# A change to a kernel

A Trainium2 kernel in raw Bass. Each change is traced through the code before it is run; then its result is given, and at the end why.

## The inputs

From the reference program:

~~~python
kernel_name = 'mk_perceiver_d2_seqx_r4_6d7c9e'
~~~

The reference program's inputs, by name, type and shape:

~~~text
x: float32 [1, 128, 256]
ctx_1024: float32 [1, 12544, 256]
mask_BxSxS2_ff1: float32 [1, 128, 12544]
L0_xattn_Wq: float32 [256, 256]
L0_xattn_bq: float32 [256]
L0_xattn_Wk: float32 [256, 256]
L0_xattn_bk: float32 [256]
L0_xattn_Wv: float32 [256, 256]
L0_xattn_bv: float32 [256]
L0_attn_ln1_w: float32 [256]
L0_attn_ln1_b: float32 [256]
L0_attn_q_w: float32 [64, 256]
L0_attn_q_b: float32 [64]
L0_attn_k_w: float32 [64, 256]
L0_attn_k_b: float32 [64]
L0_attn_v_w: float32 [256, 256]
L0_attn_v_b: float32 [256]
L0_attn_o_w: float32 [256, 256]
L0_attn_o_b: float32 [256]
L0_attn_ln2_w: float32 [256]
L0_attn_ln2_b: float32 [256]
L0_attn_f1_w: float32 [1024, 256]
L0_attn_f1_b: float32 [1024]
L0_attn_f2_w: float32 [256, 1024]
L0_attn_f2_b: float32 [256]
L0_ffn_w_gate: float32 [1024, 256]
L0_ffn_w_up: float32 [1024, 256]
L0_ffn_w_down: float32 [256, 1024]
L1_xattn_Wq: float32 [256, 256]
L1_xattn_bq: float32 [256]
L1_xattn_Wk: float32 [256, 256]
L1_xattn_bk: float32 [256]
L1_xattn_Wv: float32 [256, 256]
L1_xattn_bv: float32 [256]
L1_xattn_Wo: float32 [256, 256]
L1_xattn_bo: float32 [256]
L1_attn_time_decay: float32 [256]
L1_attn_time_first: float32 [256]
L1_attn_time_mix: float32 [256]
L1_attn_combined_mix: float32 [256]
L1_attn_Wk: float32 [256, 256]
L1_attn_Wv: float32 [256, 256]
L1_attn_Wr: float32 [256, 256]
L1_attn_Wo: float32 [256, 256]
L1_ffn_w1: float32 [1024, 256]
L1_ffn_conv_w: float32 [1024, 1, 3]
L1_ffn_conv_b: float32 [1024]
L1_ffn_w2: float32 [256, 1024]
~~~

## The kernel

This version passes the check below. Parts that the changes do not touch are left out, as marked.

~~~python
from contextlib import ExitStack
import concourse.bass as bass
from concourse import mybir
ALU = mybir.AluOpType
ACT = mybir.ActivationFunctionType
F32 = mybir.dt.float32
BF16 = mybir.dt.bfloat16
AX_X = mybir.AxisListType.X
P = 128
D = 256
DC = D // P
H = 16
HD = D // H
# ... lines 14 to 17 left out
HALF = KB // 2
SLOTS = 2 * TILES
VW = 32
STACK = 6 * HD
ROWS = STACK + 1
FF = 1024
FC = FF // P
FEAT = 64
QKV = 2 * FEAT + D
ROUND = 12582912.0
LN_EPS = 1e-5
CREDIT = 2
RING = 4
START = 1
def perceiver(nc, a, out):
    with ExitStack() as ctx:
        def sb(name, shape, dt=F32):
            return ctx.enter_context(nc.sbuf_tensor(name, shape, dt))
        signals = {}
        def sig(name):
            if name not in signals:
                signals[name] = ctx.enter_context(nc.semaphore(name))
            return signals[name]
        ps_scores = ctx.enter_context(nc.psum_tensor("ps_scores", [P, 4, 512], F32))
        ps_max = ctx.enter_context(nc.psum_tensor("ps_max", [P, 2, 512], F32))
        ps_proj = ctx.enter_context(nc.psum_tensor("ps_proj", [P, 512], F32))
        ps_out = ctx.enter_context(nc.psum_tensor("ps_out", [P, 512], F32))
# ... lines 45 to 50 left out
        k_stack = [sb(f"k_stack{b}", [P, H, KB], BF16) for b in range(2)]
        values = [sb(f"values{b}", [P, TILES, H, VW]) for b in range(2)]
        probs = [sb(f"probs{b}", [P, 8 * P]) for b in range(RING)]
        q_stack = [sb(f"q_stack{b}", [P, H * P], BF16) for b in range(2)]
        q_high = sb("q_high", [P, DC, 2, P], BF16)
        unread = sb("unread", [P, 2, HALF], BF16)
        tile_max = sb("tile_max", [P, H, 2])
        block_max = sb("block_max", [P, H])
        run_max = sb("run_max", [P, H])
        new_max = sb("new_max", [P, H], BF16)
        neg_max = sb("neg_max", [P, H], BF16)
        neg_max_t = sb("neg_max_t", [H, P], BF16)
        max_step = [sb(f"max_step{b}", [P, H]) for b in range(2)]
        decay = [sb(f"decay{b}", [P, H]) for b in range(2)]
        out_t = sb("out_t", [P, 512])
        acc = sb("acc", [P, H, VW])
        rden = sb("rden", [P, H])
        ident = sb("ident", [P, P])
        ident16 = sb("ident16", [P, P], BF16)
        causal = sb("causal", [P, P])
        ones = sb("ones", [P, P])
        ones16 = sb("ones16", [P, H * KB // P], BF16)
# ... lines 73 to 80 left out
        tern = [sb(f"tern{n}", [P, 2 * FF], BF16) for n in range(5)]
# ... lines 82 to 88 left out
        def cut(r, sizes):
# ... lines 90 to 93 left out
            assert at <= H * KB // 2
            return got
        w_qkv, w_o, w_f1, w_f2, b_qkv, b_o, b_f2 = cut(0, [DC * QKV, DC * D, DC * FF, FC * D, QKV, D, D])
# ... lines 97 to 101 left out
        (a0, a1, z, feat, feat_e, feat_t, att, vone, gelu, big, bigq, bigt, tmp, tmp2, tmp3) = cut(
            1, [D, D, QKV, P, P, DC * P, P, D + 2, FF, FF, FF // 2, FF // 2, D, D, D])
# ... lines 104 to 110 left out
        hq, hqt = [x.bitcast(BF16) for x in cut(1, [FC * (P + 2) + 2 * FC * P, FF // 2, FF // 2])[1:]]
# ... lines 112 to 116 left out
        w_sum, w_mean, w_scale = small[:, 56:61], small[:, 61:66], small[:, 66:71]
        w_inv, minus_round = small[:, 71:76], small[:, 76:77]
        scratch = nc.dram_tensor("k_parts_dram", (2, P, 3, DC, KB), BF16, kind="Internal").ap()
        scratch_r = scratch.rearrange("b (h d) j c k -> b d j c h k", d=HD)
        W_NAMES = ["L0_ffn_w_gate", "L0_ffn_w_up", "L0_ffn_w_down", "L1_ffn_w1", "L1_ffn_w2"]
        W_AT = [(0, 0), (0, 2048), (0, 4096), (1, 0), (1, 2048)]
        def w_stage(n):
            r, at = W_AT[n]
            return room[r][:, at:at + 2 * FF]
        def blk(l, i, k):
            return i * 2 + (NB * l + k), k % 2, i + (NB // 2 * l + k // 2)
        step_row = probs[2][:, 0:P]
        VALUES_AT = {0: (0,), 1: (1,), 2: (2,), 4: (3,), 5: (4,), 6: (5,), 7: (6,)}
        KEYS_AT = {8: 0, 9: 1, 10: 2, 12: 3}
        HIGH_AT = {11: 0, 13: 1}
        SUMS_AT, MIDDLE_AT, CHAIN_AT, NEG_AT = 4, 2, 9, 11
        MAXIMA_AT, at = {}, 0
        for s, count in enumerate((4, 3, 2, 2, 3, 4, 3, 4, 3, 4)):
            MAXIMA_AT[s] = range(at, at + count)
# ... lines 136 to 142 stand in the diff
        def ring(n, s):
            return probs[(SLOTS * n + s) % RING]
        def max_of(j):
            p, o = j // 2, j % 2
            hp, half = p // 2, p % 2
            return 8 * (hp // 4) + 4 * (hp % 4 // 2) + hp % 2 + 2 * o, half
        block = ctx.enter_context(nc.Block())
        @block.sync
        def _(sp):
# ... lines 152 to 155 left out
            def load_ctx(l, i, k):
                m, b, e = blk(l, i, k)
                at = (i * 2 + k) % NB if isinstance(i, int) else i * 2 + k
                sp.dma_start(ctx_t[b][:, :, :], a["ctx_t"][:, at]).then_inc(sig(f"ctx_loaded{b}"), 16)
            def load_mask_n(i, k):
                m, b, e = blk(0, i, k)
                sp.dma_start(mask_n[b][:, :], a["mask_n"][:, i * 2 + k]).then_inc(sig(f"mask_n_loaded{b}"), 16)
# ... lines 163 to 165 left out
            def read_stack(l, i, k):
                m, b, e = blk(l, i, k)
                sp.wait_ge(sig(f"parts_stored{b}"), e * 32 + 32)
                for c in range(DC):
                    for j, part in enumerate((0, 0, 0, 1, 1, 2)):
                        sp.dma_start(k_stack[b][HD * j:HD * (j + 1), 8 * c:8 * c + 8, :],
# ... lines 172 to 185 left out
            def load_v_weights(l):
                sp.dma_start(wv[:, :, :], a[f"L{l}_xattn_Wv"]).then_inc(sig("v_weights"), 16)
            def ones_row(b):
                sp.dma_start(k_stack[b][STACK:ROWS, :, :].rearrange("o h k -> o (h k)").rearrange("o (p k) -> o p k", p=P),
                             ones16[:, :]).then_inc(sig("ones_row"), 16)
            for l in range(2):
                if l == 0:
# ... lines 193 to 204 stand in the diff
                    row(lnw[:, 1, :], "L0_attn_ln1_b", D)
                    col(b_f1, "L0_attn_f1_b")
                    col(conv_w, "L1_ffn_conv_w")
                    col(conv_b, "L1_ffn_conv_b")
                    col(t_decay, "L1_attn_time_decay")
                    col(t_first, "L1_attn_time_first")
# ... lines 211 to 217 left out
                    load_ctx(0, 0, 2)
                    sp.wait_ge(sig("qn_ready"), 1)
                    load_q_weights(1)
                    sp.wait_ge(sig("ones_made"), 1)
                    sp.wait_ge(sig("tern_done"), 3)
                    ones_row(0)
                    read_stack(0, 0, 0)
                    sp.wait_ge(sig("tern_done"), 5)
                    ones_row(1)
                    sp.wait_ge(sig("max_free"), 32 + CREDIT)
                    load_mask_n(0, 2)
# ... lines 229 to 233 left out
                def steady(i, n, prep, more):
# ... lines 235 to 248 left out
                    if more:
                        sp.wait_ge(sig("v_ready"), me * TILES + 2 * TILES)
                        sp.wait_ge(sig("k_ready"), me * 4 + 8)
                        load_ctx(l, i, n + 3)
                        if l == 0 and n < NB - 3:
                            sp.wait_ge(sig("max_free"), me * 32 + 64 + CREDIT)
                            load_mask_n(i, n + 3)
# ... lines 256 to 264 left out
                if l == 0:
                    load_v_weights(1)
# ... lines 267 to 284 left out
        def _(pool):
            nc.gpsimd.memset(ident[:, :], 0.0).then_inc(sig("pool_fill"), 1)
            nc.gpsimd.memset(ident16[:, :], 0.0).then_inc(sig("pool_fill"), 1)
            nc.gpsimd.memset(causal[:, :], 1.0).then_inc(sig("pool_fill"), 1)
            pool.wait_ge(sig("pool_fill"), 3)
            for t in (ident, ident16):
# ... lines 291 to 297 left out
            for b in range(2):
                nc.gpsimd.memset(values[b][:, :, :, HD:HD + 1], 1.0).then_inc(sig("values_filled"), 1)
# ... lines 300 to 307 left out
            def bias(i, k, which):
# ... lines 309 to 312 left out
                nc.gpsimd.tensor_scalar(t, t, 1.0, 10000.0, ALU.subtract, ALU.mult).then_inc(sig(f"bias_{which}"), 1)
            for l in range(2):
                def steady(i, n, prep, keys):
                    if l == 0 and n < NB - 2:
                        bias(i, n + 2, "n")
                    if prep:
                        low(l, i, n + 1)
                        if l == 0 and n < NB - 1:
                            bias(i, n + 1, "t")
                    if keys:
                        residual(l, i, n + 2)
                if l == 0:
                    bias(0, 0, "n")
                    residual(0, 0, 0)
                    low(0, 0, 0)
                    bias(0, 0, "t")
                    bias(0, 1, "n")
# ... lines 330 to 339 left out
        def _(act):
# ... lines 341 to 343 left out
            def turned(k, src, dst):
                act.wait_ge(sig("turned"), k + 1)
                nc.scalar.copy(dst, src).then_inc(sig("turned_copied"), 1)
            act.sem_inc(sig("exp_done"), CREDIT)
            act.sem_inc(sig("sums_copied"), START)
            def abs_sum(n):
                act.wait_ge(sig(f"tern_loaded{n}"), 16)
                if n:
                    act.wait_ge(sig("abs_sums"), n)
                nc.scalar.activation(probs[2][:, :].bitcast(BF16), w_stage(n), ACT.Abs,
                                     accum_out=w_sum[:, n:n + 1]).then_inc(sig("abs_sums"), 1)
# ... lines 355 to 368 stand in the diff
                    if j == 0 and not (l == 0 and isinstance(i, int) and 2 * i + k == 0):
                        act.wait_ge(sig("k_low"), m)
                    oc, half = j // 2, j % 2
                    cols = slice(HALF * half, HALF * (half + 1))
                    nc.scalar.activation(k_full[:, oc, cols], bank[:, 0:HALF], ACT.Identity,
                                         bias=bk[:, oc:oc + 1]).then_inc(sig("k_copied"), 1)
                def high(i, k, c):
# ... lines 376 to 380 left out
                    nc.scalar.copy(k_high[b][:, c, :], k_full[:, c, :]).then_inc(sig("k_high"), 1)
                def values_out(i, k, t, bank=ps_proj):
# ... lines 383 to 386 left out
                    nc.scalar.copy(values[b][:, t, :, 0:HD],
                                   bank[:, 0:D].rearrange("p (h d) -> p h d", h=H)).then_inc(sig("v_copied"), 1)
                def max_out(i, k):
# ... lines 390 to 395 left out
                    act.dma_start(q_stack[b][STACK:ROWS, :].rearrange("o (h q) -> o h q", h=H),
                                  neg_max_t[:, :]).then_inc(sig(f"max_row{b}"), 16)
                def sums_out(i, n):
# ... lines 399 to 401 left out
                    nc.scalar.copy(out_t[:, :], ps_out[:, :]).then_inc(sig("sums_copied"), 1)
                def steady(i, n, attend, prep, maxi, keys):
                    m, b, e = blk(l, i, n)
                    for s in range(SLOTS):
                        if attend and s == 2 and n > 0:
                            sums_out(i, n - 1)
                        if attend:
# ... lines 409 to 412 left out
                            else:
                                act.wait_ge(sig("pv_done"), m * SLOTS + s + 1)
                                act.wait_ge(sig("scores_ready"), m * SLOTS + s + 1)
                                src = ps_scores[:, 2 * (s % 2):2 * (s % 2) + 2, :].rearrange("p a n -> p (a n)")
# ... lines 417 to 419 left out
                        if prep and s in VALUES_AT:
                            for t in VALUES_AT[s]:
                                values_out(i, n + 1, t)
                        if keys and s in HIGH_AT:
                            high(i, n + 2, HIGH_AT[s])
# ... lines 425 to 445 stand in the diff
                        steady(i, n, True, True, True, True)
                steady(0, 11, True, True, True, True)
                steady(0, 12, True, True, True, l == 0)
                steady(0, 13, True, l == 0, False, l == 0)
                sums_out(0, 13)
                if l == 0:
                    ln_root(1)
                    ln_root(2)
                    turned(1, ps_max[:, 0, 0:D], xn_t[:, :, :].rearrange("p c t -> p (c t)"))
# ... lines 455 to 457 left out
                    nc.scalar.copy(feat_t[0:FEAT, :], ps_max[0:FEAT, 0, 0:D]).then_inc(sig("feat_t_ready"), 1)
                    turned(2, ps_max[:, 1, 0:D], xn_t[:, :, :].rearrange("p c t -> p (c t)"))
                    ln_root(3)
                    turned(3, ps_max[:, 0, 0:D], xn_t[:, :, :].rearrange("p c t -> p (c t)"))
                    for c in range(FC):
                        act.wait_ge(sig("f1_ready"), 4 * (c // 4) + 4)
                        nc.scalar.activation(three(gelu, FC)[:, c, :], ps_scores[:, c // 4, 128 * (c % 4):128 * (c % 4) + 128],
                                             ACT.Gelu, bias=b_f1[:, c:c + 1]).then_inc(sig("gelu_ready"), 1)
                    ln_root(4)
                    act.wait_ge(sig("xq_turned"), 1)
                    nc.scalar.copy(bigt.bitcast(BF16)[:, 0:D], ps_max[:, 0, :].bitcast(BF16)[:, 0:D]).then_inc(sig("xq_ready"), 1)
                    act.wait_ge(sig("gate_ready"), 1)
                    nc.scalar.activation(gelu, ps_scores[:, 0:2, :].rearrange("p a n -> p (a n)"), ACT.Silu,
                                         scale=stat[:, 20:21]).then_inc(sig("silu_ready"), 1)
                    act.wait_ge(sig("hq_turned"), 1)
                    nc.scalar.copy(bigt.bitcast(BF16), ps_max[:, 0, :].bitcast(BF16)).then_inc(sig("hq_ready"), 1)
            turned(5, ps_max[:, 0, 0:D], xn_t[:, :, :].rearrange("p c t -> p (c t)"))
            ln_root(6)
            act.wait_ge(sig("turned"), 7)
            nc.scalar.copy(three(rt)[:, :, 1:P + 1], ps_max[:, 1, 0:D].rearrange("p (c t) -> p c t", c=DC)).then_inc(sig("turned_copied"), 1)
# ... lines 478 to 480 left out
            nc.scalar.activation(num, ps_scores[:, 1, 0:D], ACT.Exp, scale=-1.0).then_inc(sig("r_exp"), 1)
# ... lines 482 to 485 left out
            nc.scalar.copy(xn_t[:, :, :].rearrange("p c t -> p (c t)").bitcast(BF16)[:, 0:D], ps_max[:, 0, :].bitcast(BF16)[:, 0:D]).then_inc(sig("gq_ready"), 1)
# ... lines 487 to 489 left out
            nc.scalar.copy(hqt, ps_max[:, 1, :].bitcast(BF16)).then_inc(sig("sq_ready"), 1)
        @block.vector
        def _(dve):
            links = [0]
            def link(ins):
                links[0] += 1
                ins.then_inc(sig("dve_link"), 1)
                dve.wait_ge(sig("dve_link"), links[0])
# ... lines 498 to 501 left out
            def ln(k, src, dst, then):
                link(v.bn_stats(stat[:, 0:6], src))
                link(v.bn_aggr(stat[:, 6:8], stat[:, 0:6]))
                v.tensor_scalar(stat[:, 8:9], stat[:, 7:8], LN_EPS, None, ALU.add).then_inc(sig("ln_var"), 1)
                dve.wait_ge(sig("ln_std"), k + 1)
                link(v.reciprocal(stat[:, 10:11], stat[:, 9:10]))
                ins = v.tensor_scalar(dst, src, stat[:, 6:7], stat[:, 10:11], ALU.subtract, ALU.mult)
# ... lines 509 to 512 left out
            def quant(src, width, dst, wn, at):
                link(v.tensor_reduce(stat[:, 12:13], src, AX_X, ALU.max, apply_absolute_value=True))
                link(v.tensor_scalar(stat[:, 13:14], stat[:, 12:13], 1e-5, None, ALU.max))
                link(v.reciprocal(stat[:, 14:15], stat[:, 13:14]))
                link(v.tensor_scalar(stat[:, 15:16], stat[:, 14:15], 127.0, None, ALU.mult))
                for n, w in enumerate(wn):
                    link(v.tensor_scalar(stat[:, at + n:at + n + 1], stat[:, 13:14], 1.0 / 127.0, w_inv[:, w:w + 1], ALU.mult, ALU.mult))
                link(v.tensor_scalar(tmp_big(width), src, stat[:, 15:16], ROUND, ALU.mult, ALU.add))
                link(v.tensor_scalar(tmp_big(width), tmp_big(width), ROUND, -128.0, ALU.subtract, ALU.max))
                return v.tensor_scalar(dst, tmp_big(width), 127.0, None, ALU.min)
            def tmp_big(width):
                return probs[0][:, 0:width]
            dve.sem_inc(sig("max_free"), CREDIT)
            dve.sem_inc(sig("acc_steps"), START)
            link(v.memset(ones[:, :], 1.0))
            v.memset(ones16[:, :], 1.0).then_inc(sig("ones_made"), 1)
            link(v.memset(minus_round, -ROUND))
            dve.wait_ge(sig("x_loaded"), 16)
# ... lines 531 to 536 stand in the diff
                qr = probs[0][:, D:2 * D]
                qn = probs[1][:, :].bitcast(BF16)[:, 0:6 * D].rearrange("p (h j d) -> p h j d", h=H, j=6)
                hd = lambda t: t.rearrange("p (h d) -> p h d", h=H)
# ... lines 540 to 557 stand in the diff
                    if not (l == 0 and isinstance(i, int) and 2 * i + k == 0):
                        m1, b1, e1 = blk(l, i, k - 1)
                        dve.wait_ge(sig(f"parts_stored{b1}"), e1 * 32 + 32)
                    v.tensor_copy(k_tail[:, 0], k_full[:, :, :]).then_inc(sig("k_middle"), 1)
                def maximum(i, k, j):
                    m, b, e = blk(l, i, k)
                    h, half = max_of(j)
                    if j == 0 and l == 0:
                        dve.wait_ge(sig("bias_n"), m + 1)
                    if j == 0 and not (l == 0 and isinstance(i, int) and 2 * i + k == 0):
                        dve.wait_ge(sig("max_chain"), m * 5)
                    dve.wait_ge(sig("max_ready"), m * 32 + j + 1)
                    if l == 0:
                        dve.wait_ge(sig("max_free"), m * 32 + j + 1)
                        dve.sem_inc(sig("max_started"), 1)
                        ins = v.tensor_tensor_reduce(unread[:, j % 2, :], ps_max[:, j % 2, 0:HALF], mask_n[b][:, HALF * half:HALF * (half + 1)],
                                                     1.0, -3e38, ALU.add, ALU.max, tile_max[:, h, half:half + 1])
                    else:
                        ins = v.tensor_reduce(tile_max[:, h, half:half + 1], ps_max[:, j % 2, 0:HALF], AX_X, ALU.max)
                    ins.then_inc(sig("max_free"), 1)
                def chain(i, k):
# ... lines 579 to 586 left out
                    v.tensor_scalar(neg_max[:, :], new_max[:, :], -1.0, None, ALU.mult).then_inc(c, 1)
# ... lines 588 to 590 left out
                def neg_out(i, k):
# ... lines 592 to 596 left out
                    v.tensor_copy(neg_max_t[:, :], ps_proj[0:H, :].bitcast(BF16)[:, 0:P]).then_inc(sig("neg_max_copied"), 1)
                def add_sums(i, n):
                    m, b, e = blk(l, i, n)
                    dve.wait_ge(sig("decay_ready"), m + 1)
                    v.tensor_tensor(acc[:, :, :], acc[:, :, :], decay[b][:, :].unsqueeze(2).to_broadcast([P, H, VW]),
                                    ALU.mult).then_inc(sig("acc_steps"), 1)
                    dve.wait_ge(sig("acc_steps"), m * 2 + 1 + START)
                    dve.wait_ge(sig("sums_turned"), m + 1 + START)
                    v.tensor_tensor(acc[:, :, :], acc[:, :, :], ps_proj[:, :].rearrange("p (h w) -> p h w", h=H),
                                    ALU.add).then_inc(sig("acc_steps"), 1)
                    dve.wait_ge(sig("acc_steps"), m * 2 + 2 + START)
                def steady(i, n, attend, prep, maxi, keys):
                    m, b, e = blk(l, i, n)
                    for s in range(SLOTS):
                        if attend and l == 0:
# ... lines 612 to 615 left out
                            v.tensor_tensor(ring(n, s)[:, :].rearrange("p (h q) -> p h q", h=8),
                                            ps_scores[:, 2 * (s % 2):2 * (s % 2) + 2, :].rearrange("p a (h q) -> p (a h) q", q=P),
                                            mask_t[b][:, s // 2, :].unsqueeze(1).to_broadcast([P, 8, P]),
                                            ALU.add).then_inc(sig("scores_biased"), 1)
                        if attend and s == SUMS_AT and n > 0:
                            add_sums(i, n - 1)
                        if prep and s == MIDDLE_AT:
                            middle(i, n + 1)
                        if maxi and s in MAXIMA_AT:
                            for j in MAXIMA_AT[s]:
                                maximum(i, n + 1, j)
                        if maxi and s == CHAIN_AT:
# ... lines 628 to 648 stand in the diff
                        steady(i, n, True, True, True, True)
                steady(0, 11, True, True, True, True)
                steady(0, 12, True, True, True, l == 0)
                steady(0, 13, True, l == 0, False, l == 0)
                add_sums(0, 13)
                link(v.reciprocal(rden[:, :], acc[:, :, HD]))
                link(v.tensor_tensor(hd(probs[1][:, 0:D]), acc[:, :, 0:HD], rden[:, :].unsqueeze(2).to_broadcast([P, H, HD]), ALU.mult))
                if l == 0:
                    x1, x2 = xs[1][:, :], xs[0][:, :]
                    link(v.tensor_tensor(probs[1][:, 0:D], probs[1][:, 0:D], bv[0][:, :], ALU.add))
                    out_(v.tensor_tensor(x1, probs[1][:, 0:D], x_in[:, :], ALU.add), "weights_free")
# ... lines 660 to 662 left out
                    link(v.tensor_tensor(xn[:, :], xn[:, :], lnw[:, 0, :], ALU.mult))
                    out_(v.tensor_tensor(xn[:, :], xn[:, :], lnw[:, 1, :], ALU.add), "ln1_applied")
                    dve.wait_ge(sig("mid_weights"), 16 * 9)
                    dve.wait_ge(sig("qkv_ready"), 1)
                    link(v.tensor_tensor(z, ps_proj[:, 0:QKV], b_qkv, ALU.add))
# ... lines 668 to 671 left out
                    out_(v.scalar_tensor_tensor(out=feat, in0=z[:, 0:P], scalar=0.0, in1=feat_e, op0=ALU.max, op1=ALU.add), "feat_ready")
                    dve.wait_ge(sig("att_ready"), 1)
                    dve.wait_ge(sig("idents"), 3)
                    out_(v.tensor_tensor(att, ps_proj[:, 0:P], causal[:, :], ALU.mult), "att_masked")
                    dve.wait_ge(sig("num_ready"), 1)
                    link(v.tensor_scalar(stat[:, 16:17], ps_out[:, D:D + 1], 1e-6, None, ALU.add))
                    link(v.reciprocal(stat[:, 17:18], stat[:, 16:17]))
                    out_(v.tensor_scalar(tmp, ps_out[:, 0:D], stat[:, 17:18], None, ALU.mult), "lin_ready")
                    dve.wait_ge(sig("o_ready"), 1)
                    link(v.tensor_tensor(a1, ps_proj[:, 0:D], b_o, ALU.add))
                    link(v.tensor_tensor(a1, a1, a0, ALU.add))
                    ln(3, a1, xn[:, :], None)
                    dve.wait_ge(sig("ln2_loaded"), 32)
                    link(v.tensor_tensor(xn[:, :], xn[:, :], lnw[:, 0, :], ALU.mult))
                    out_(v.tensor_tensor(xn[:, :], xn[:, :], lnw[:, 1, :], ALU.add), "ln2_applied")
                    dve.wait_ge(sig("f2_ready"), 1)
                    link(v.tensor_tensor(tmp, ps_proj[:, 0:D], b_f2, ALU.add))
                    link(v.tensor_tensor(tmp, tmp, a1, ALU.add))
                    link(v.tensor_tensor(x2, tmp, x1, ALU.add))
# ... lines 691 to 694 left out
                    link(v.scalar_tensor_tensor(out=big, in0=ps_scores[:, 2:4, :].rearrange("p a n -> p (a n)"), scalar=stat[:, 21:22],
                                                in1=gelu, op0=ALU.mult, op1=ALU.mult))
                    out_(quant(big, FF, bigq.bitcast(BF16), (2,), 22), "hq_made")
                    dve.wait_ge(sig("down_ready"), 1)
                    out_(v.scalar_tensor_tensor(out=xs[1][:, :], in0=ps_proj[:, 0:D], scalar=stat[:, 22:23], in1=x2,
                                                op0=ALU.mult, op1=ALU.add), "mid_free")
            out_(v.tensor_tensor(xn[:, :], probs[1][:, 0:D], bv[1][:, :], ALU.add), "ov_ready")
            x4, x5, x6 = xs[0][:, :], xs[1][:, :], xs[0][:, :]
            dve.wait_ge(sig("wo_ready"), 1)
            link(v.tensor_tensor(xn[:, :], ps_proj[:, 0:D], bo[:, :], ALU.add))
            link(v.tensor_tensor(x4, xn[:, :], xs[1][:, :], ALU.add))
# ... lines 706 to 710 left out
            v.tensor_scalar(one_mix, t_mix, -1.0, 1.0, ALU.mult, ALU.add)
            v.tensor_scalar(decay_t, t_decay, 1.0 / P, None, ALU.mult)
            v.tensor_scalar(first_t, t_first, 1.0 / P, None, ALU.mult)
# ... lines 714 to 716 left out
            for c in range(DC):
                now, before, after = r3[:, c, 1:P + 1], r3[:, c, 0:P], r3[:, c, 2:P + 2]
                link(v.tensor_scalar(xm3[:, c, :], now, t_mix[:, c:c + 1], None, ALU.mult))
                link(v.scalar_tensor_tensor(out=xm3[:, c, :], in0=before, scalar=one_mix[:, c:c + 1], in1=xm3[:, c, :], op0=ALU.mult, op1=ALU.add))
                ins = v.scalar_tensor_tensor(out=xm3[:, c, :], in0=(before, after)[c], scalar=c_mix[:, c:c + 1], in1=xm3[:, c, :],
                                             op0=ALU.mult, op1=ALU.add)
                ins.then_inc(sig("xm_ready"), 1)
            dve.wait_ge(sig("kvr_ready"), 1)
            out_(v.tensor_scalar(kk, ps_scores[:, 0, 0:D], 60.0, None, ALU.min), "k_min")
            dve.wait_ge(sig("k_exp"), 1)
            for c in range(DC):
                v.tensor_tensor_scan(pm3[:, c, 1:P + 1], decay_t[:, c:c + 1].to_broadcast([P, P]), kk3[:, c, :], -1e38, ALU.add, ALU.max)
                link(v.tensor_scalar(uk3[:, c, :], kk3[:, c, :], first_t[:, c:c + 1], None, ALU.add))
# ... lines 730 to 734 left out
            for c in range(DC):
                v.scalar_tensor_tensor(out=d4[:, 2, c], in0=pm3[:, c, 0:P], scalar=decay_t[:, c:c + 1], in1=pm3[:, c, 1:P + 1],
                                       op0=ALU.add, op1=ALU.subtract)
# ... lines 738 to 740 left out
            vps = ps_scores[:, 0, D:2 * D].rearrange("p (c t) -> p c t", c=DC)
            link(v.tensor_tensor(three(ev), vps, e4[:, 3], ALU.mult))
            for c in range(DC):
                v.tensor_tensor_scan(three(aa)[:, c, 1:P + 1], e4[:, 2, c], three(ev)[:, c, :], 0.0, ALU.mult, ALU.add)
                link(v.tensor_tensor_scan(three(bb)[:, c, 1:P + 1], e4[:, 2, c], e4[:, 3, c], 0.0, ALU.mult, ALU.add))
            link(v.tensor_tensor(three(den), three(bb)[:, :, 0:P], e4[:, 0], ALU.mult))
            link(v.tensor_tensor(three(den), three(den), e4[:, 1], ALU.add))
            link(v.scalar_tensor_tensor(out=den, in0=num, scalar=1.0, in1=den, op0=ALU.add, op1=ALU.mult))
            link(v.reciprocal(den, den))
            link(v.tensor_tensor(three(ev), vps, e4[:, 1], ALU.mult))
            link(v.tensor_tensor(three(num), three(aa)[:, :, 0:P], e4[:, 0], ALU.mult))
            link(v.tensor_tensor(num, num, ev, ALU.add))
            out_(v.tensor_tensor(num, num, den, ALU.mult), "wkv_ready")
            dve.wait_ge(sig("rwkv_ready"), 1)
            link(v.tensor_tensor(x5, ps_proj[:, 0:D], x4, ALU.add))
# ... lines 756 to 760 left out
            link(v.tensor_copy(step_row, ps_proj[:, 0:P]))
            dve.wait_ge(sig("w1_ready"), 1)
            link(v.tensor_tensor(hp[:, :, 1:P + 1], ps_scores[:, 0:2, :].rearrange("p a (c t) -> p (a c) t", t=P),
                                 step_row.unsqueeze(1).to_broadcast([P, FC, P]), ALU.mult))
            for c in range(FC):
                v.tensor_scalar(hc[:, c, :], hp[:, c, 1:P + 1], conv_w[:, c, 1:2], conv_b[:, c:c + 1], ALU.mult, ALU.add).then_inc(sig("conv_mid"), 1)
            dve.wait_ge(sig("conv_mid"), FC)
            for c in range(FC):
                v.scalar_tensor_tensor(out=hc[:, c, :], in0=hp[:, c, 0:P], scalar=conv_w[:, c, 0:1], in1=hc[:, c, :],
                                       op0=ALU.mult, op1=ALU.add).then_inc(sig("conv_mid"), 1)
            dve.wait_ge(sig("conv_mid"), 2 * FC)
            for c in range(FC):
                ins = v.scalar_tensor_tensor(out=hc[:, c, :], in0=hp[:, c, 2:P + 2], scalar=conv_w[:, c, 2:3], in1=hc[:, c, :],
                                             op0=ALU.mult, op1=ALU.add)
            ins.then_inc(sig("conv_done"), 1)
            dve.wait_ge(sig("hs_turned"), 1)
            out_(quant(ps_scores[:, 2:4, :].rearrange("p a n -> p (a n)"), FF, hq, (4,), 26), "sq_made")
            dve.wait_ge(sig("w2_ready"), 1)
            v.scalar_tensor_tensor(out=x6, in0=ps_proj[:, 0:D], scalar=stat[:, 26:27], in1=x5,
                                   op0=ALU.mult, op1=ALU.add).then_inc(sig("result"), 1)
        @block.tensor
        def _(pe):
            mm, tr = nc.tensor.matmul, nc.tensor.transpose
            def turn(src, dst):
                for c in range(DC):
                    last = tr(dst[:, P * c:P * (c + 1)], src[:, P * c:P * (c + 1)], ident[:, :])
                return last
            def project(dst, w, src=xn_t):
                for c in range(DC):
                    last = mm(dst, src[:, c, :], w[:, c, :], start=(c == 0), stop=(c == DC - 1))
                return last
            pe.sem_inc(sig("pv_done"), RING)
            pe.sem_inc(sig("sums_turned"), START)
            pe.wait_ge(sig("idents"), 3)
            for l in range(2):
                pe.wait_ge(sig("xn_ready"), l + 1)
                turn(xn, ps_max[:, 0, :]).then_inc(sig("turned"), 1)
# ... lines 798 to 816 stand in the diff
                        pe.wait_ge(sig("v_weights"), 16 * (1 if not isinstance(i, int) or l == 0 and 2 * i + k < NB else 2))
                        pe.wait_ge(sig(f"ctx_loaded{b}"), e * 16 + 16)
                    for c in range(DC):
                        last = mm(bank[:, 0:D], ctx_t[b][:, c, P * t:P * (t + 1)], wv[:, c, :], start=(c == 0), stop=(c == DC - 1))
                    last.then_inc(sig("v_ready"), 1)
                def keys_in(i, k, j, bank=ps_proj):
                    m, b, e = blk(l, i, k)
                    oc, half = j // 2, j % 2
                    if j == 0:
                        pe.wait_ge(sig("k_weights"), 32 * (1 if not isinstance(i, int) or l == 0 and 2 * i + k < NB else 2))
                        pe.wait_ge(sig(f"ctx_loaded{b}"), e * 16 + 16)
                    for c in range(DC):
                        last = mm(bank[:, 0:HALF], wk[:, c, P * oc:P * (oc + 1)], ctx_t[b][:, c, HALF * half:HALF * (half + 1)],
                                  start=(c == 0), stop=(c == DC - 1))
                    last.then_inc(sig("k_ready"), 1)
                def maximum(i, k, j):
                    m, b, e = blk(l, i, k)
                    h, half = max_of(j)
                    c, g, z = h // 8, h % 8 // 2, h % 2
                    rows = slice(32 * g, 32 * (g + 1))
                    if j % H == 0:
                        pe.wait_ge(sig("k_high"), m * 2 + c + 1)
                    pe.wait_ge(sig("max_free"), m * 32 + j + 1)
                    mm(ps_max[:, j % 2, 0:HALF], q_high[rows, c, z, :],
                       k_high[b][rows, c, HALF * half:HALF * (half + 1)], start=True, stop=True).then_inc(sig("max_ready"), 1)
                def scores(i, n, s):
# ... lines 843 to 854 left out
                    for j in range(8):
                        h = 8 * (s % 2) + j
                        last = mm(ps_scores[:, 2 * (s % 2) + j // 4, P * (j % 4):P * (j % 4 + 1)],
# ... lines 858 to 860 left out
                def weigh(i, n, s, part):
# ... lines 862 to 867 left out
                    for j in range(4 * part, 4 * part + 4):
                        h = 8 * (s % 2) + j
                        g, c = h % 4, h // 4
                        last = mm(ps_out[VW * g:VW * (g + 1), P * c:P * (c + 1)], values[b][:, s // 2, h, :],
# ... lines 872 to 875 left out
                def turn_sums(i, n):
                    m, b, e = blk(l, i, n)
                    pe.wait_ge(sig("sums_copied"), m + 1 + START)
                    for c in range(4):
                        last = tr(ps_proj[:, P * c:P * (c + 1)], out_t[:, P * c:P * (c + 1)], ident[:, :])
                    last.then_inc(sig("sums_turned"), 1)
                def neg_in(i, k):
                    pe.wait_ge(sig("max_chain"), blk(l, i, k)[0] * 5 + 4)
                    tr(ps_proj[0:H, :].bitcast(BF16)[:, 0:P], neg_max[:, :], ident16[:, :]).then_inc(sig("neg_max_turned"), 1)
                def steady(i, n, attend, prep, maxi, keys):
# ... lines 886 to 891 left out
                    for s in range(SLOTS):
                        maxima = list(MAXIMA_AT.get(s, ())) if maxi else []
                        def some_maxima(count):
                            for j in maxima[:count]:
                                maximum(i, n + 1, j)
# ... lines 897 to 905 left out
                        if keys and s in KEYS_AT:
                            bank_read(("k_copied", m2 * 4 + KEYS_AT[s] + 1))
                            keys_in(i, n + 2, KEYS_AT[s])
# ... lines 909 to 912 left out
                        if weigh_now:
                            weigh(i, late[0], late[1], 0)
                        some_maxima(2)
                        if weigh_now:
                            weigh(i, late[0], late[1], 1)
# ... lines 918 to 941 stand in the diff
                    for n in range(1, 3):
                        steady(i, n, True, True, True, True)
                steady(0, 11, True, True, True, True)
                steady(0, 12, True, True, True, l == 0)
                steady(0, 13, True, l == 0, False, l == 0)
                for s in (SLOTS - 2, SLOTS - 1):
# ... lines 948 to 953 left out
                if l == 0:
                    pe.wait_ge(sig("mid_weights"), 16 * 9)
                    pe.wait_ge(sig("ln1_applied"), 1)
                    turn(xn, ps_max[:, 0, :]).then_inc(sig("turned"), 1)
                    pe.wait_ge(sig("turned_copied"), 2)
                    project(ps_proj[:, 0:QKV], w_qkv).then_inc(sig("qkv_ready"), 1)
                    pe.wait_ge(sig("feat_ready"), 1)
                    for n in range(2):
                        last = tr(ps_max[0:FEAT, 0, P * n:P * (n + 1)], feat[:, FEAT * n:FEAT * (n + 1)], ident[:, :])
                    last.then_inc(sig("feat_turned"), 1)
                    pe.wait_ge(sig("feat_t_ready"), 1)
                    mm(ps_proj[:, 0:P], feat_t[0:FEAT, P:2 * P], feat_t[0:FEAT, 0:P], start=True, stop=True).then_inc(sig("att_ready"), 1)
                    pe.wait_ge(sig("att_masked"), 1)
                    pe.wait_ge(sig("v_one"), 1)
                    mm(ps_out[:, 0:D + 1], att, vone[:, 0:D + 1], start=True, stop=True).then_inc(sig("num_ready"), 1)
                    pe.wait_ge(sig("lin_ready"), 1)
                    turn(tmp, ps_max[:, 1, :]).then_inc(sig("turned"), 1)
                    pe.wait_ge(sig("turned_copied"), 3)
                    project(ps_proj[:, 0:D], w_o).then_inc(sig("o_ready"), 1)
                    pe.wait_ge(sig("ln2_applied"), 1)
                    turn(xn, ps_max[:, 0, :]).then_inc(sig("turned"), 1)
                    pe.wait_ge(sig("turned_copied"), 4)
                    for c in range(FC):
                        for k in range(DC):
                            last = mm(ps_scores[:, c // 4, P * (c % 4):P * (c % 4 + 1)], w_f1[:, k, P * c:P * (c + 1)], xn_t[:, k, :],
                                      start=(k == 0), stop=(k == DC - 1))
                        last.then_inc(sig("f1_ready"), 1)
                    for c in range(FC):
                        pe.wait_ge(sig("gelu_ready"), c + 1)
                        last = mm(ps_proj[:, 0:D], three(gelu, FC)[:, c, :], w_f2[:, c, :], start=(c == 0), stop=(c == FC - 1))
# ... lines 984 to 986 left out
                    for c in range(DC):
                        last = tr(ps_max[:, 0, :].bitcast(BF16)[:, P * c:P * (c + 1)], xq[:, P * c:P * (c + 1)], ident16[:, :])
                    last.then_inc(sig("xq_turned"), 1)
                    pe.wait_ge(sig("xq_ready"), 1)
                    pe.wait_ge(sig("tern_done"), 5)
                    xqt = bigt.bitcast(BF16)[:, 0:D]
                    for n in range(2):
                        for half in range(2):
                            for k in range(DC):
                                last = mm(ps_scores[:, 2 * n + half, :], xqt[:, P * k:P * (k + 1)],
                                          tern[n][:, FF * k + 512 * half:FF * k + 512 * (half + 1)], start=(k == 0), stop=(k == DC - 1))
                    last.then_inc(sig("gate_ready"), 1)
                    pe.wait_ge(sig("hq_made"), 1)
                    for c in range(FC):
                        last = tr(ps_max[:, 0, :].bitcast(BF16)[:, P * c:P * (c + 1)], xq[:, P * c:P * (c + 1)], ident16[:, :])
                    last.then_inc(sig("hq_turned"), 1)
                    pe.wait_ge(sig("hq_ready"), 1)
                    for c in range(FC):
                        last = mm(ps_proj[:, 0:D], bigt.bitcast(BF16)[:, P * c:P * (c + 1)], tern[2][:, D * c:D * (c + 1)],
# ... lines 1006 to 1008 left out
            turn(xn, ps_max[:, 0, :]).then_inc(sig("turned"), 1)
            pe.wait_ge(sig("turned_copied"), 6)
            project(ps_proj[:, 0:D], wo).then_inc(sig("wo_ready"), 1)
            pe.wait_ge(sig("rn_ready"), 1)
            turn(xn, ps_max[:, 1, :]).then_inc(sig("turned"), 1)
            pe.wait_ge(sig("xm_ready"), DC)
            pe.wait_ge(sig("mid_weights"), 16 * 13)
            for n in range(3):
                for o in range(DC):
                    for c in range(DC):
                        last = mm(ps_scores[:, n // 2, D * (n % 2) + P * o:D * (n % 2) + P * (o + 1)], w_kvro[:, n, c, P * o:P * (o + 1)],
# ... lines 1020 to 1022 left out
            project(ps_proj[:, 0:D], w_kvro[:, 3], three(num)).then_inc(sig("rwkv_ready"), 1)
            pe.wait_ge(sig("gq_made"), 1)
            for c in range(DC):
                last = tr(ps_max[:, 0, :].bitcast(BF16)[:, P * c:P * (c + 1)], hq[:, P * c:P * (c + 1)], ident16[:, :])
            last.then_inc(sig("gq_turned"), 1)
            tr(ps_proj[:, 0:P], stat[:, 24:25].to_broadcast([P, P]), ident[:, :]).then_inc(sig("step_rows"), 1)
            pe.wait_ge(sig("gq_ready"), 1)
            gqt = xn_t[:, :, :].rearrange("p c t -> p (c t)").bitcast(BF16)
            for c in range(FC):
                for k in range(DC):
                    last = mm(ps_scores[:, c // 4, P * (c % 4):P * (c % 4 + 1)], tern[3][:, FF * k + P * c:FF * k + P * (c + 1)],
# ... lines 1034 to 1036 left out
            for c in range(FC):
                last = tr(ps_scores[:, 2 + c // 4, P * (c % 4):P * (c % 4 + 1)], hs[:, c, :], ident[:, :])
            last.then_inc(sig("hs_turned"), 1)
            pe.wait_ge(sig("sq_made"), 1)
            for c in range(FC):
                last = tr(ps_max[:, 1, :].bitcast(BF16)[:, P * c:P * (c + 1)], hq[:, P * c:P * (c + 1)], ident16[:, :])
            last.then_inc(sig("sq_turned"), 1)
            pe.wait_ge(sig("sq_ready"), 1)
            for c in range(FC):
                last = mm(ps_proj[:, 0:D], hqt[:, P * c:P * (c + 1)], tern[4][:, D * c:D * (c + 1)], start=(c == 0), stop=(c == FC - 1))
            last.then_inc(sig("w2_ready"), 1)
def laid_out(inputs):
# ... lines 1049 to 1076 left out
    for n in ("L0_ffn_w_gate", "L0_ffn_w_up", "L0_ffn_w_down", "L1_ffn_w1", "L1_ffn_w2"):
        got[n] = cols(i[n]).reshape(P, 2 * FF)
# ... lines 1079 to 1097 left out
~~~

## The check

Each version is built for the chip and then run in the instruction-level simulator with its race detector on. The run must end, and the outputs must be finite and agree with the reference within bounds. A version can fail by a data race, a semaphore race, a deadlock, NaN or inf, wrong values, a read of memory that it has not written, or a refusal by the build. The simulator fills memory that was never written with NaN and refuses most reads of bytes that still belong to an earlier tile. The race detector takes semaphore waits and drains, with what follows from them, as order. Queue order serves between TensorE's matmuls and transposes, except in the row-tile case below; on another engine it does not order a compute instruction's write after an earlier compute instruction's read, whatever the distance. It also counts as data races, when nothing orders them, two engines on one PSUM bank and 32-partition quadrant, reads included; two matmuls from different row tiles of one tiling mode into one bank and quadrant; and two Pool instructions in which different Q7 cores both read or both write the same 16 partitions, the cores being counted from each operand's start partition. A wait on an engine's compute instruction covers its earlier compute instructions. Most reads of SBUF or PSUM bytes last written under another tensor's name are refused, padding included.

## Change 1, to the kernel above

~~~diff
--- before.py
+++ after.py
@@ -136,7 +136,7 @@
             at += count
         assert at == 2 * H
         def first_bank(u):
-            return ps_proj if u % 5 == 4 else ps_scores[:, u % 5, :]
+            return ps_proj if u % 5 == 4 else ps_scores[:, (u + 2) % 5 % 4 if u % 5 > 1 else u % 5 + 2, :]
         FIRST = [("k", 0, j, ("k_copied", j + 1)) for j in range(4)]
         FIRST += [("v", 0, t, ("v_copied", t + 1)) for t in range(TILES)]
         FIRST += [("k", 1, j, ("k_copied", 4 + j + 1)) for j in range(4)]
@@ -193,12 +193,12 @@
                     load_q_weights(0)
                     load_k_weights(0)
                     load_ctx(0, 0, 0)
-                    load_mask_n(0, 0)
-                    load_v_weights(0)
                     for n, name in enumerate(W_NAMES):
                         sp.dma_start(w_stage(n), a[name]).then_inc(sig(f"tern_loaded{n}"), 16)
-                        if n == 0:
-                            load_ctx(0, 0, 1)
+                        if n == 1:
+                            load_mask_n(0, 0)
+                    load_v_weights(0)
+                    load_ctx(0, 0, 1)
                     load_mask_t(0, 0)
                     load_mask_n(0, 1)
                     row(lnw[:, 0, :], "L0_attn_ln1_w", D)
@@ -355,14 +355,16 @@
             for l in range(2):
                 ln_root(5 * l)
                 turned(4 * l, ps_max[:, 0, 0:D], xn_t[:, :, :].rearrange("p c t -> p (c t)"))
+                if l == 0:
+                    abs_sum(0)
+                act.wait_ge(sig("q_turned"), 3 * l + 1)
+                nc.scalar.copy(q_high[:, :, :, :].rearrange("p c z q -> p (c z q)"),
+                               ps_max[:, 1, 0:D].bitcast(BF16)).then_inc(sig("q_stacked"), 1)
                 for g in range(2):
-                    act.wait_ge(sig("q_turned"), 3 * l + g + 1)
+                    act.wait_ge(sig("q_turned"), 3 * l + g + 2)
                     for b in range(2):
                         nc.scalar.copy(q_stack[b][0:STACK, 1024 * g:1024 * (g + 1)],
                                        ps_scores[0:STACK, g, :].bitcast(BF16)).then_inc(sig("q_stacked"), 1)
-                act.wait_ge(sig("q_turned"), 3 * l + 3)
-                nc.scalar.copy(q_high[:, :, :, :].rearrange("p c z q -> p (c z q)"),
-                               ps_scores[:, 2, 0:D].bitcast(BF16)).then_inc(sig("q_stacked"), 1)
                 def keys_out(i, k, j, bank=ps_proj):
                     m, b, e = blk(l, i, k)
                     act.wait_ge(sig("k_ready"), m * 4 + j + 1)
@@ -425,21 +427,22 @@
                         if maxi and s == NEG_AT:
                             max_out(i, n + 1)
                 if l == 0:
+                    def tern_out(n):
+                        act.wait_ge(sig("tern_rounded"), n + 1)
+                        nc.scalar.activation(tern[n][:, :], w_stage(n), ACT.Identity, bias=minus_round).then_inc(sig("tern_done"), 1)
                     for u, (what, k, j, said) in enumerate(FIRST):
                         if u == 4:
                             for c in range(DC):
                                 high(0, 0, c)
                             act.wait_ge(sig("values_filled"), 4)
                         (keys_out if what == "k" else values_out)(0, k, j, first_bank(u))
-                        if u > 4 and u % 2:
-                            abs_sum((u - 5) // 2)
+                        if u in (0, 1, 4, 5):
+                            abs_sum({0: 1, 1: 2, 4: 3, 5: 4}[u])
+                        if 5 < u < 11:
+                            tern_out(u - 6)
                     for c in range(DC):
                         high(0, 1, c)
                 max_out(0, 0)
-                if l == 0:
-                    for n in range(5):
-                        act.wait_ge(sig("tern_rounded"), n + 1)
-                        nc.scalar.activation(tern[n][:, :], w_stage(n), ACT.Identity, bias=minus_round).then_inc(sig("tern_done"), 1)
                 steady(0, 0, True, True, True, True)
                 with act.Fori(0, 5) as i:
                     for n in range(1, 3):
@@ -531,6 +534,8 @@
             for l in range(2):
                 x_in, x_out = xs[l], xs[1 - l]
                 ln(5 * l, x_in[:, :], xn[:, :], ("xn_ready", l + 1))
+                qz = unread[:, :, :].rearrange("p a k -> p (a k)")[:, 0:2 * D].rearrange("p (z g o d) -> p z g o d", z=2, o=2, d=HD)
+                link(v.memset(qz, 0.0))
                 dve.wait_ge(sig("q_weights"), 48 * (l + 1))
                 dve.wait_ge(sig("q_ready"), l + 1)
                 qf = probs[0][:, 0:D]
@@ -540,18 +545,15 @@
                 link(v.tensor_tensor(qf, ps_proj[:, 0:D], bq[:, :], ALU.add))
                 link(v.tensor_scalar(qf, qf, HD ** -0.5, None, ALU.mult))
                 link(v.tensor_copy(qn[:, :, 0, :], hd(qf)))
+                for odd in range(2):
+                    v.tensor_copy(qz[:, odd, :, odd, :], qn[:, odd::2, 0, :]).then_inc(sig("q_high_ready"), 1)
                 link(v.tensor_tensor(hd(qr), hd(qf), qn[:, :, 0, :], ALU.subtract))
                 link(v.tensor_copy(qn[:, :, 1, :], hd(qr)))
                 v.tensor_tensor(qn[:, :, 2, :], hd(qr), qn[:, :, 1, :], ALU.subtract)
                 v.tensor_copy(qn[:, :, 3, :], qn[:, :, 0, :])
                 v.tensor_copy(qn[:, :, 4, :], qn[:, :, 1, :])
                 out_(v.tensor_copy(qn[:, :, 5, :], qn[:, :, 0, :]), "qn_ready", l + 1)
-                qz = unread[:, :, :].rearrange("p a k -> p (a k)")[:, 0:2 * D].rearrange("p (z g o d) -> p z g o d", z=2, o=2, d=HD)
-                link(v.memset(qz, 0.0))
-                for odd in range(2):
-                    v.tensor_copy(qz[:, odd, :, odd, :], qn[:, odd::2, 0, :]).then_inc(sig("q_high_ready"), 1)
                 link(v.memset(run_max[:, :], -1e30))
-                link(v.memset(acc[:, :, :], 0.0))
                 def middle(i, k):
                     m, b, e = blk(l, i, k)
                     dve.wait_ge(sig("k_residual"), m + 1)
@@ -628,21 +630,22 @@
                             chain(i, n + 1)
                         if maxi and s == NEG_AT:
                             neg_out(i, n + 1)
+                if l == 0:
+                    for n in range(5):
+                        w, mean, scale = w_stage(n), w_mean[:, n:n + 1], w_scale[:, n:n + 1]
+                        dve.wait_ge(sig("w_sums"), n + 1)
+                        link(v.tensor_scalar(mean, ps_out[:, n:n + 1], 1.0 / (FF * D), 1e-5, ALU.mult, ALU.max))
+                        link(v.reciprocal(scale, mean))
+                        v.tensor_copy(w_inv[:, n:n + 1], mean).then_inc(sig("w_inv_ready"), 1)
+                        link(v.tensor_scalar(w, w, scale, -1.0, ALU.mult, ALU.max))
+                        v.tensor_scalar(w, w, 1.0, ROUND, ALU.min, ALU.add).then_inc(sig("tern_rounded"), 1)
                 for j in range(2 * H):
                     maximum(0, 0, j)
-                    if j == H and l == 0:
+                    if j == H // 2 and l == 0:
                         middle(0, 0)
                 chain(0, 0)
                 neg_out(0, 0)
-                if l == 0:
-                    dve.wait_ge(sig("w_sums"), 1)
-                    link(v.tensor_scalar(w_mean, ps_out[:, 0:5], 1.0 / (FF * D), 1e-5, ALU.mult, ALU.max))
-                    link(v.reciprocal(w_scale, w_mean))
-                    link(v.tensor_copy(w_inv, w_mean))
-                    for n in range(5):
-                        w = w_stage(n)
-                        link(v.tensor_scalar(w, w, w_scale[:, n:n + 1], -1.0, ALU.mult, ALU.max))
-                        v.tensor_scalar(w, w, 1.0, ROUND, ALU.min, ALU.add).then_inc(sig("tern_rounded"), 1)
+                link(v.memset(acc[:, :, :], 0.0))
                 steady(0, 0, True, True, True, True)
                 with dve.Fori(0, 5) as i:
                     for n in range(1, 3):
@@ -798,19 +801,6 @@
                 pe.wait_ge(sig("q_weights"), 48 * (l + 1))
                 pe.wait_ge(sig("turned_copied"), 4 * l + 1)
                 project(ps_proj[:, 0:D], wq).then_inc(sig("q_ready"), 1)
-                pe.wait_ge(sig("qn_ready"), l + 1)
-                for h in range(H):
-                    qn = probs[1][:, :].bitcast(BF16)[:, STACK * h:STACK * (h + 1)]
-                    last = tr(ps_scores[0:STACK, h // 8, :].bitcast(BF16)[:, P * (h % 8):P * (h % 8 + 1)], qn, ident16[:, :])
-                    if h % 8 == 7:
-                        last.then_inc(sig("q_turned"), 1)
-                pe.wait_ge(sig("q_high_ready"), 2 * (l + 1))
-                qz = unread[:, :, :].rearrange("p a k -> p (a k)")
-                for c in range(DC):
-                    for z in range(2):
-                        last = tr(ps_scores[:, 2, :].bitcast(BF16)[:, P * (2 * c + z):P * (2 * c + z + 1)],
-                                  qz[:, D * z + P * c:D * z + P * (c + 1)], ident16[:, :])
-                last.then_inc(sig("q_turned"), 1)
                 def values_in(i, k, t, bank=ps_proj):
                     m, b, e = blk(l, i, k)
                     if t == 0:
@@ -918,24 +908,48 @@
                         if maxi and s == NEG_AT:
                             bank_read(("neg_max_copied", m1 + 1))
                             neg_in(i, n + 1)
-                pe.wait_ge(sig("q_stacked"), 5 * (l + 1))
-                j = 0
-                if l == 0:
+                if l == 0:
+                    keys_in(0, 0, 0, first_bank(0))
+                pe.wait_ge(sig("q_high_ready"), 2 * (l + 1))
+                qz = unread[:, :, :].rearrange("p a k -> p (a k)")
+                for c in range(DC):
+                    for odd in range(2):
+                        last = tr(ps_max[:, 1, :].bitcast(BF16)[:, P * (2 * c + odd):P * (2 * c + odd + 1)],
+                                  qz[:, D * odd + P * c:D * odd + P * (c + 1)], ident16[:, :])
+                last.then_inc(sig("q_turned"), 1)
+                pe.wait_ge(sig("qn_ready"), l + 1)
+                for h in range(H):
+                    qn = probs[1][:, :].bitcast(BF16)[:, STACK * h:STACK * (h + 1)]
+                    last = tr(ps_scores[0:STACK, h // 8, :].bitcast(BF16)[:, P * (h % 8):P * (h % 8 + 1)], qn, ident16[:, :])
+                    if h % 8 == 7:
+                        last.then_inc(sig("q_turned"), 1)
+                if l == 0:
+                    def w_sum_in(n):
+                        pe.wait_ge(sig("abs_sums"), n + 1)
+                        mm(ps_out[:, n:n + 1], ones[:, :], w_sum[:, n:n + 1], start=True, stop=True).then_inc(sig("w_sums"), 1)
+                    w_sum_in(0)
                     for u, (what, k, t, said) in enumerate(FIRST):
+                        if u == 0:
+                            continue
+                        if u == 2:
+                            pe.wait_ge(sig("q_stacked"), 5)
                         if u > 4:
                             before = FIRST[u - 5][3]
                             pe.wait_ge(sig(before[0]), before[1])
-                            for j in range(3 * (u - 5), 3 * (u - 5) + 3):
+                        if 3 < u < 8:
+                            w_sum_in(u - 3)
+                        if u > 6:
+                            for j in range(4 * (u - 7), 4 * (u - 7) + 4):
                                 maximum(0, 0, j)
                         (keys_in if what == "k" else values_in)(0, k, t, first_bank(u))
                     for u in range(len(FIRST) - 5, len(FIRST)):
                         pe.wait_ge(sig(FIRST[u][3][0]), FIRST[u][3][1])
-                for j in range(30 if l == 0 else 0, 2 * H):
-                    maximum(0, 0, j)
+                else:
+                    pe.wait_ge(sig("q_stacked"), 6)
+                    for j in range(2 * H):
+                        maximum(0, 0, j)
                 neg_in(0, 0)
-                if l == 0:
-                    pe.wait_ge(sig("abs_sums"), 5)
-                    mm(ps_out[:, 0:5], ones[:, :], w_sum, start=True, stop=True).then_inc(sig("w_sums"), 1)
+                pe.wait_ge(sig("q_stacked"), 5 * (l + 1))
                 pe.wait_ge(sig("ones_row"), 32 * (l + 1))
                 steady(0, 0, True, True, True, True)
                 with pe.Fori(0, 5) as i:
~~~

### Trace

1. The hunks, in order.
- `first_bank`: the PSUM bank of each first-block projection, in `ps_scores` banks 0..3 or `ps_proj`.
- Sync: the `mask_n`, `wv` and second `ctx` loads move behind the `W_NAMES` loads.
- Activation start: `abs_sum(0)` is hoisted. `q_high` is copied from `ps_max[:, 1]` before the `q_stack` copies, and the `q_turned` thresholds change.
- Activation `FIRST` loop: `abs_sum` follows u = 0, 1, 4, 5, and `tern_out` follows u = 6..10.
- Vector: the `qz` memset and copies come earlier, the `acc` memset later. The ternary loop moves before the maxima and is split per weight, reading `ps_out[:, n:n + 1]`. `middle` moves to j = 8.
- Tensor: the transposes move after `keys_in(0, 0, 0, first_bank(0))`. `w_sum_in(n)` writes `ps_out` column n, maxima go four per u from u = 7, and the `q_stacked` waits become 5, 6 and 5*(l+1).

2. Bank map by hand. `FIRST` starts with four key entries (u = 0..3). VALUES_AT covers tiles 0..6, so TILES = 7 gives u = 4..10, and four more keys give u = 11..14, 15 entries in all. The expression is `(u + 2) % 5 % 4 if u % 5 > 1 else u % 5 + 2`.
- u=0: bank 2. u=1: bank 3.
- u=2: 4 % 5 = 4, 4 % 4 = 0, so bank 0.
- u=3: 5 % 5 = 0, 0 % 4 = 0, so bank 0.
- u=4: `ps_proj`.
- u=7: 9 % 5 = 4, so bank 0. u=8: 10 % 5 = 0, so bank 0. u=12 and 13 likewise give bank 0.

The period of five therefore uses banks 2, 3, 0, 0 and `ps_proj`. Bank 1 is never used, and bank 0 serves two consecutive entries.

3. Does anything order the reuse between u=2 and u=3? At u=2 Tensor does `pe.wait_ge(sig("q_stacked"), 5)`, then `keys_in` with j=2. Its waits stand only under `if j == 0`. It writes bank 0 columns 0:HALF and raises `k_ready` to 3. At u=3 neither `if u > 4` nor `if 3 < u < 8` applies, and j=3 has no wait in `keys_in`. Its first matmul has start=True and writes the same columns.
Activation reads u=2's result in `keys_out`: `act.wait_ge(sig("k_ready"), m * 4 + j + 1)`, that is 3, then an Identity activation of `bank[:, 0:HALF]`, raising `k_copied` to 3. Tensor waits for `k_copied` >= 3 only at u=7. So the write of u=3 and the Activation read of u=2 are unordered, on the same bytes of bank 0 in all quadrants. The Trainium skill's PSUM page says that such a pair on one bank and quadrant is a collision that the hardware does not arbitrate. This stands on every schedule as a missing order.

4. Later trips. At u=7 the wait is for entry 2, while u=3 also occupied bank 0. `before = FIRST[3][3]` comes only at u=8, so the u=3 read and the u=7 write are unordered by that wait. At u=7 the maxima, issued ahead of the projection, wait on `k_high`, which needs the copies of all four keys of block 0 in the Activation order (`high` runs at u=4 after `keys_out` 0..3), so u=3's read is covered before `keys_in`/`values_in` at u=7. But u=8's write follows u=7's with only entry 3 waited for by `k_copied`. u=7's copy is awaited at u=12, so the same overlap recurs there, subject to the waits inside the maxima of u=8, which concern `max_free` and do not name u=7's copy.

5. Were banks 0 and 1 free of the query transposes by u=2? The transposes write `ps_scores[0:STACK, 0..1]`. Activation makes one `q_high` copy and four `q_stack` copies, 5 increments, and u=2 waits for 5. u=0 and u=1 use banks 2 and 3. That part closes.

6. `q_turned` counts: Tensor raises it once for `q_high`, then at h=7 and h=15. Activation waits for 3l+1, then 3l+2 and 3l+3. These agree. For l=1, `q_stacked` >= 6 means the first copy of that layer, `q_high`, and `q_stacked` >= 10 stands before `steady`. Only Activation raises it, in order. Closed.

7. Who reads `ps_out` while `w_sum_in` writes? `w_sum_in(0)` raises `w_sums` to 1, and Vector then reads `ps_out[:, 0:1]` after `dve.wait_ge(sig("w_sums"), n + 1)`. At u=4 Tensor runs `w_sum_in(1)`, waiting only `pe.wait_ge(sig("abs_sums"), n + 1)` = 2. `abs_sum(1)` in Activation follows `keys_out` of u=0 and waits for `tern_loaded1` and `abs_sums` 1, with no wait on Vector. The u=2 wait on `q_stacked` reaches back to `qn_ready`, which precedes that Vector read. So a Tensor write of column 1 and a Vector read of column 0 share one bank and all quadrants with no order. Disjoint columns do not help, since the skill's PSUM page counts bank and quadrant. This is a second unordered pair, and it repeats for u=5..7.

8. Could a cycle of waits stop the run first? Activation's `abs_sum(0)` needs only its load. Tensor issues u=0 and the transposes without needing Activation beyond `turned_copied`. `w_sum_in(4)` at u=7 needs `abs_sums` 5, raised after u=5. `tern_out(0)` after u=6 needs `tern_rounded` 1, which needs `w_sums` 1, issued before u=1. Vector reaches the maxima after `w_sums` 5, which u=7 issues ahead of its own maxima. No cycle appears in the printed lines.

9. Is `q_high` safe in `ps_max` bank 1? The first odd maximum is issued at u=7, after `q_stacked` 5; for l=1, after 6. `unread` receives the maxima's output only after `max_ready`, which follows the `qz` transposes on Tensor. Both close. The operands are legal: bf16 transposes into a bitcast PSUM view with even unit-step runs, and no Pool or DMA access to PSUM.

10. Weighing. The values would be wrong too if u=3 overwrote u=2 before the copy, but the detector meets the missing order as such. Step 3 and step 7 are both certain on the printed waits and are of one class. The forecast is a PSUM data race, with the bank 0 reuse between u=2 and u=3, or the `ps_out` column pair, named first.

Verdict before the run: it fails with a data race (chance of passing: 2 in 100).

### Result

The version failed with a data race.

~~~text
PsumBankConflict: PSUM bank conflict (core 0): PE WRITE(ps_out) and the earlier DVE READ(ps_out) both use PSUM bank 7, partitions 0-31, and nothing orders them: the earlier instruction is DVE instruction #22 and engine PE is only synchronized with DVE instructions through #20.
Prior Instruction I-2098 : DVE TensorScalarPtr wait:S[w_sums]>=1 out=[dt.float32@small_set+61:[[96, 128], [1, 1]]] in=[dt.float32@ps_out_set:[[512, 128], [1, 1]], 0.000003814697265625, 0.00001] op0=AluOpType.mult reverse0=False op1=AluOpType.max reverse1=False apply_transpose=False is_tensor_scalar_addr=False is_scalar_tensor_tensor=False is_tensor_tensor_scan=False negate_second_output=False  update:S[dve_link]++1
Current Instruction I-4685 :  PE Matmult wait:S[abs_sums]>=2 out=[dt.float32@ps_out_set+1:[[512, 128], [1, 1]]] in=[dt.float32@small_set+57:[[96, 128], [1, 1]], dt.float32@ones_set:[[128, 128], [1, 128]]] start_tensor_calc=True stop_tensor_calc=True tile_size=(128, 128) tile_position=(0, 0)  update:S[w_sums]++1
~~~

## Trying a fix

Step 7: Tensor's I-4685, `w_sum_in(1)`, waits `abs_sums` >= 2 only, so DVE #22 (I-2098), reading `ps_out` column 0 in bank 7, is unordered. Each later sum must wait for `w_inv_ready`. Steps 2 to 4 hold a second fault: the bank map must name four distinct banks.

~~~diff
--- before.py
+++ after.py
@@ -137,5 +137,5 @@
         assert at == 2 * H
         def first_bank(u):
-            return ps_proj if u % 5 == 4 else ps_scores[:, (u + 2) % 5 % 4 if u % 5 > 1 else u % 5 + 2, :]
+            return ps_proj if u % 5 == 4 else ps_scores[:, (u % 5 + 2) % 4, :]
         FIRST = [("k", 0, j, ("k_copied", j + 1)) for j in range(4)]
         FIRST += [("v", 0, t, ("v_copied", t + 1)) for t in range(TILES)]
@@ -927,4 +927,6 @@
                     def w_sum_in(n):
                         pe.wait_ge(sig("abs_sums"), n + 1)
+                        if n:
+                            pe.wait_ge(sig("w_inv_ready"), n)
                         mm(ps_out[:, n:n + 1], ones[:, :], w_sum[:, n:n + 1], start=True, stop=True).then_inc(sig("w_sums"), 1)
                     w_sum_in(0)
~~~

`w_inv_ready` reaches n only after Vector's linked read of column n - 1. That read needs `w_sums` n, already issued, so no cycle appears. The new map gives banks 2, 3, 0, 1 and `ps_proj`; every reuse is then five entries apart, which the wait on `FIRST[u - 5]` covers, and banks 0 and 1 stay behind `q_stacked` 5. The remaining risk is a third fault in moved loads or left-out lines. Chance of passing: 88 in 100.

The patched version passed the check.

The run confirms the two edits together under the check; the patched version was not run on a chip. The `w_inv_ready` wait cures the missing order, and gives up letting `w_sum_in(n)` start before Vector has read and copied the earlier column's mean. The bank map is right by the code, but no run tested that hunk alone. The read of column 4 needs no mend: `max_free` >= 3 at j = 2, raised by Vector's first maximum, covers it.

## Why change 1 failed

The rule that decides the case stands in the check and in the Trainium skill's PSUM page: two engines are kept apart by bank and 32-partition quadrant, not by columns, reads included.

Before the change one matmul wrote `ps_out[:, 0:5]` after `abs_sums` 5, and Vector read it once afterwards, so no later sum matmul met that read.

On a chip the skill's page says such a collision is not arbitrated, raises an error and mostly gives colliding readers wrong data. The missing order can therefore do harm if the two accesses overlap; whether they would is not run.

The trace in hindsight. Step 7 decided it: it names the very pair in the message and the reach back to `qn_ready`. One detail of step 1 is false: `load_mask_n(0, 0)` does not move behind all the `W_NAMES` loads but stands after the second of the five (`if n == 1`); the verdict does not rest on it. Recounted, these hold: banks 2, 3, 0, 0 and `ps_proj`; 15 entries; 32 maxima from u = 7; `q_stacked` 5; `k_copied` 3 awaited only at u = 7. Step 10 left open which pair comes first, and the result settles it as `ps_out`. The bank 0 reuse of steps 3 and 4 was not reported, but the code shows it, and in the patched version the four banks are distinct. The count of 15 in step 2 rests partly on TILES, inferred from `VALUES_AT`.

To carry over. When one PSUM matmul and its read are split into per-column pieces, check that each later write is ordered, directly or through other waits, with the other engine's read of the earlier piece wherever both touch one bank and quadrant, because disjoint columns do not separate them; and when a bank-rotation formula changes, evaluate it for every residue.
